# A change to a kernel

A Trainium2 kernel in Tile. Each change is traced through the code before it is run; then its result is given, and at the end why.

## The inputs

From the reference program:

~~~python
kernel_name = 'mk_seq_postln_d1_jaxref_r4_fa05a4'
~~~

The reference program's inputs, by name, type and shape:

~~~text
L0_attn_x: float32 [8, 1024, 256]
L0_attn_Wq: float32 [256, 256]
L0_attn_bq: float32 [256]
L0_attn_Wk: float32 [256, 256]
L0_attn_bk: float32 [256]
L0_attn_Wv: float32 [256, 256]
L0_attn_bv: float32 [256]
L0_attn_Wo: float32 [256, 256]
L0_attn_bo: float32 [256]
L0_ffn_router_w0: float32 [256, 32]
L0_ffn_wg0: float32 [32, 256, 128]
L0_ffn_wu0: float32 [32, 256, 128]
L0_ffn_wd0: float32 [32, 128, 256]
L0_ffn_router_w1: float32 [256, 32]
L0_ffn_wg1: float32 [32, 256, 128]
L0_ffn_wu1: float32 [32, 256, 128]
L0_ffn_wd1: float32 [32, 128, 256]
~~~

## The kernel

This version passes the check below. Parts that the changes do not touch are left out, as marked.

~~~python
from collections import defaultdict
from contextlib import ExitStack, nullcontext
import numpy as np
import concourse.bass as bass
import concourse.tile as tile
from concourse import mybir
from concourse.bass import ds, ts
from concourse.masks import make_identity
from concourse._compat import with_exitstack
F32 = mybir.dt.float32
F32R = mybir.dt.float32r
BF16 = mybir.dt.bfloat16
I32 = mybir.dt.int32
U32 = mybir.dt.uint32
AF = mybir.ActivationFunctionType
ALU = mybir.AluOpType
AX = mybir.AxisListType
P = 128
B, L, D = 8, 1024, 256
H, DH = 16, 16
E, HID, TOPK = 32, 128, 2
NG = H // 4
NTB = L // P
NT = B * NTB
NV = B * 2 * NG
CAP = B * L
BLK = 128
NBLK = B * L * TOPK // BLK + E
LEVELS = (2, 4, 6, 7, 8)
DONE = {b: (b * L * TOPK + E * (BLK - 1)) // BLK for b in LEVELS}
EARLY = ((B - 1) * L * TOPK - E * (BLK - 1)) // BLK
RUN = NBLK - E // 2
NOWHERE = 1 << 22
EPS = 1e-5
SPB = 2 * NG * NTB
NS = B * SPB
LEAD = 5
FIRST = 3
DMA = 4
MAX, TABLES, TAIL, MAKE, SCATTER, PARTS = range(6)
RATES = {"pe": (0.28, 0.7), "dve": (0.14, 0.8), "act": (0.2, 0.8), "pool": (1.25, 1.5)}
LAST_RATES = {**RATES, "dve": (0.28, 0.8)}
END_RATES = {"pe": (0.4, 0.7), "dve": (1.0, 1.0), "act": (0.3, 0.8), "pool": (1.25, 1.5)}
BLOCK_RATES = {"pe": (0.35, 0.7), "dve": (0.42, 0.8), "act": (0.4, 0.8), "pool": (0.31, 1.1)}
PINNED = True
KQ = 96
QPARTS = (0, 1, 2, 0, 1, 0)
KPARTS = (0, 0, 0, 1, 1, 2)
def bc(ap, axis, n):
    ap = ap.unsqueeze(axis)
    shape = list(ap.shape)
    shape[axis] = n
    return ap.to_broadcast(shape)
@with_exitstack
def postln_attn_moe_kernel(ctx: ExitStack, tc: tile.TileContext, x, xt, w, small, bo, wgu0, wd0, wgu1, wd1,
                           rope, out):
    nc = tc.nc
    PSUM = bass.MemoryType.PSUM
    const = ctx.enter_context(tc.tile_pool(name="const", bufs=1))
    dram = ctx.enter_context(tc.tile_pool(name="dram", bufs=1, space=bass.MemoryType.DRAM))
    xs = [dram.tile([E * CAP, D], F32, name=f"xs{g}") for g in range(2)]
    md = [dram.tile([E * CAP, 2], F32, name=f"md{g}") for g in range(2)]
    yk = [dram.tile([2 * B * L + NBLK * BLK, D], F32, name=f"yk{g}") for g in range(2)]
    yd = dram.tile([B * L, D], F32, name="yd")
    qd = [dram.tile([H, 2, 6, DH // 2, L], BF16, name=f"qd{i}") for i in range(2)]
    kd = [dram.tile([H, 2, 6, DH // 2, L], BF16, name=f"kd{i}") for i in range(2)]
    avd = [dram.tile([H, 32, L], F32, name=f"avd{i}") for i in range(2)]
    rzd = [dram.tile([P, 64], F32, name=f"rzd{i}") for i in range(2)]
    xv = x.rearrange("b l d -> (b l) d").rearrange("(t p) d -> p t d", p=P)
    ydv = yd.rearrange("(t p) d -> p t d", p=P)
    order = tc.keep_in_program_order
    def load(dst, src):
        return order(nc.sync.dma_start(dst, src))
    class InOrder:
        pinned = False
        def __init__(self, engine):
            self.engine, self.last = engine, {}
        def __getattr__(self, name):
            f = getattr(self.engine, name)
            def traced(*a, **k):
                i = f(*a, **k)
                self.last.pop("other", None)
                self.last["other"] = i.ins
                return order(i) if InOrder.pinned else i
            return traced
    pe, act, dve, gps = (InOrder(e) for e in (nc.tensor, nc.scalar, nc.vector, nc.gpsimd))
    def scatter_rows(kind, out, rows, src):
        last = [i for k, i in gps.last.items() if k != kind]
        with tc.issue_after(last[-1]) if last else nullcontext():
            ins = nc.gpsimd.indirect_dma_start(out=out[:, :], out_offset=bass.IndirectOffsetOnAxis(ap=rows, axis=0),
                                               in_=src, in_offset=None).ins
        gps.last.pop(kind, None)
        gps.last[kind] = ins
        return ins
    ident = const.tile([P, P], F32, name="ident")
    make_identity(nc, ident)
    epsc = const.tile([P, 1], F32, name="epsc")
    nc.vector.memset(epsc, EPS)
    iota_e = const.tile([P, E], F32, name="iota_e")
    nc.gpsimd.iota(iota_e, pattern=[[1, E]], base=0, channel_multiplier=0,
                   allow_small_or_imprecise_dtypes=True)
    iota_p = const.tile([P, 1], F32, name="iota_p")
    nc.gpsimd.iota(iota_p, pattern=[[1, 1]], base=0, channel_multiplier=1,
                   allow_small_or_imprecise_dtypes=True)
    count = const.tile([P, 2 * E], F32, name="count")
    nc.vector.memset(count, 0.0)
    make, attn, after, rest, final = (ExitStack() for _ in range(5))
    def pool(stack, name, bufs, side="left", **kw):
        return stack.enter_context(tc.tile_pool(name=name, bufs=bufs, side=side, **kw))
    t2, t4 = pool(rest, "t2", 3, "right"), pool(rest, "t4", 4, "right")
    t1, w4 = pool(after, "t1", 1, "right"), pool(after, "w4", 4, "right")
    a1, a2, a3 = (pool(attn, f"a{i}", i, "right") for i in (1, 2, 3))
    qs, ks, vt, free = [None] * 3, [None] * 3, [None] * 2, {}
    def ring(stack, i):
        r = pool(stack, f"ring{i}", 1, "right")
        qs[i] = r.tile([KQ + 3, 4, 512], BF16, name=f"qs{i}")
        ks[i] = r.tile([KQ + 3, 2, 4, 512], BF16, name=f"ks{i}")
    def values_of(stack, i):
        vt[i] = pool(stack, f"vt{i}", 1, "right").tile([P, NTB, H, DH + 1], F32, name=f"vt{i}")
    ring(attn, (NV - 1) % 3)
    values_of(attn, (B - 1) % 2)
    for step, what, i in ((NS - NTB, ring, (NV - 2) % 3), (NS - 2 * NTB, ring, (NV - 3) % 3),
                          (SPB * (B - 1), values_of, B % 2)):
        free[step] = ExitStack()
        what(free[step], i)
    wpool = pool(make, "wpool", 1)
    cs = wpool.tile([P, 2, L], F32, name="cs")
    wqT, wkT = ([wpool.tile([P, 2, 2, P], F32R, name=f"w{n}T{i}") for i in range(2)] for n in "qk")
    wvT = [wpool.tile([P, 2, D], F32R, name=f"wvT{i}") for i in range(2)]
    bqc = wpool.tile([P, 2], F32, name="bqc")
    bkc = wpool.tile([P, 2], F32, name="bkc")
    zero = wpool.tile([P, D], F32, name="zero")
    nowhere = wpool.tile([P, E, 2], F32, name="nowhere")
    identb = a1.tile([P, P], BF16, name="identb")
    nc.vector.tensor_copy(identb, ident)
    woT = [t1.tile([P, 2, D], F32R, name=f"woT{i}") for i in range(2)]
    wr = t1.tile([P, 2, 2 * E], F32, name="wr")
    bob = t1.tile([P, D], F32, name="bob")
    iota_k = t1.tile([P, 2], F32, name="iota_k")
    nc.gpsimd.iota(iota_k, pattern=[[1, 2]], base=0, channel_multiplier=0,
                   allow_small_or_imprecise_dtypes=True)
    onesb = t1.tile([P, P], BF16, name="onesb")
    nc.vector.memset(onesb, 1.0)
    before = t1.tile([P, P], BF16, name="before")
    nc.gpsimd.memset(before, 1.0)
    nc.gpsimd.affine_select(out=before, in_=before, compare_op=ALU.is_gt, fill=0.0, base=0,
                            pattern=[[1, P]], channel_multiplier=-1)
    iota_t = t1.tile([P, NT], F32, name="iota_t")
    nc.gpsimd.iota(iota_t, pattern=[[2 * P, NT]], base=0, channel_multiplier=2,
                   allow_small_or_imprecise_dtypes=True)
    p1 = pool(after, "p1", 3, space=PSUM)
    p2 = pool(attn, "p2", 2, space=PSUM)
    pa = pool(attn, "pa", 1, space=PSUM)
    w4k = pool(make, "w4k", 2)
    xp = pool(make, "xp", 2)
    rp = pool(make, "rp", 3)
    def ps2(name):
        return p2.tile([P, 2, 512], F32, tag="p2", name=name)
    def bank(name, dt=F32):
        return p1.tile([P, 512], dt, tag="p1", name=name)
    xin = {}
    def load_x(b, half):
        xin[b, half] = w4k.tile([P, 2, 512], F32, tag="xin", name=f"xin{b}_{half}")
        load(xin[b, half], xt[b, half])
    def split(hi, lo, src):
        nc.scalar.copy(hi, src)
        nc.vector.tensor_tensor(lo, src, hi, ALU.subtract)
    av = pa.tile([P, 512], F32, name="av")
    nc.vector.memset(av, 0.0)
    with tc.tile_pool(name="wload", bufs=1) as wl:
        wn = wl.tile([P, 4, 2, D], F32, name="wn")
        nc.scalar.dma_start(wn[:, 0:2], w[:, 0:2])
        for half in range(2):
            load_x(0, half)
        sm = wl.tile([P, 6], F32, name="sm")
        nc.scalar.dma_start(sm, small[:, 0:6])
        load(cs, rope)
        nc.scalar.dma_start(wn[:, 2:4], w[:, 2:4])
        bo1 = wl.tile([P, D], F32, name="bo1")
        load(bo1, bo.partition_broadcast(P))
        load(wr.rearrange("p c e -> p (c e)"), small[:, 6:])
        nc.vector.tensor_copy(bkc, sm[:, 0:2])
        nc.vector.tensor_copy(bqc, sm[:, 2:4])
        bvc = sm[:, 4:6]
        wof = wn[:, 3]
        for n, dst in enumerate((wkT, wqT, wvT, woT)):
            split(*(t if n >= 2 else t.rearrange("p c a m -> p c (a m)") for t in dst), wn[:, n])
        bvr = wl.tile([P, 2, P], F32, name="bvr")
        nc.vector.memset(bvr, 1.0)
        for c in range(2):
            nc.vector.tensor_scalar_mul(bvr[:, c, :], bvr[:, c, :], bvc[:, c : c + 1])
        ps = ps2("psbo")
        for c in range(2):
            nc.tensor.matmul(ps[:, 0, 0:D], bvr[:, c, :], wof[:, c, :], start=(c == 0), stop=(c == 1))
        nc.vector.tensor_tensor(bob, bo1, ps[:, 0, 0:D], ALU.add)
    for i in range(3):
        nc.gpsimd.memset(ks[i][KQ : KQ + 3], 1.0)
    for v in vt:
        nc.gpsimd.memset(v[:, :, :, DH:], 1.0)
    nc.gpsimd.memset(zero, 0.0)
    nc.gpsimd.memset(nowhere[:, :, 0], float(NOWHERE))
    nc.gpsimd.memset(nowhere[:, :, 1], 0.0)
    ptp = pool(make, "ptp", 6)
    def zeros(g, q):
        def first(a):
            return a.rearrange("(e n) d -> n e d", e=E)[0:P]
        load(first(xs[g])[:, ts(q, 8), :], bc(zero, 1, 8))
        if q == 0:
            load(first(md[g]), nowhere)
    xT, raw, pt = {}, {}, {}
    def products(out, lhs, rhs, part):
        steps = [(i, j, c) for i, j in ((0, 0), (0, 1), (1, 0)) for c in range(2)]
        for n, (i, j, c) in enumerate(steps):
            if n % part == 0:
                yield int(n > 0), dict(pe=0.64)
            pe.matmul(out, lhs(i, c), rhs(j, c), start=n == 0, stop=n == len(steps) - 1)
    def split_x(b, half, eng):
        x = xin.pop((b, half))
        hi, lo = xT[b, half] = [xp.tile([P, 2, 512], F32R, tag=f"xT{i}", name=f"xT{b}_{half}_{i}") for i in range(2)]
        for c in range(2):
            yield 1, dict(act=0.5)
            act.copy(hi[:, c, :], x[:, c, :])
        for c in range(2):
            yield 1, dict(pool=1.2)
            eng.tensor_tensor(lo[:, c, :], x[:, c, :], hi[:, c, :], ALU.subtract)
    def project_qk(b, op, half):
        r = raw[b, op, half] = rp.tile([P, 2, 512], F32, tag="raw", name=f"raw{b}_{op}_{half}")
        x = xT[b, half]
        w, bias = ((wqT, bqc), (wkT, bkc))[op]
        for a in range(2):
            yield 1, dict(bank=1)
            ps = bank(f"psqk{b}_{op}_{half}_{a}")
            yield from products(ps, lambda i, c: w[i][:, c, a, :], lambda j, c: x[j][:, c, :], 3)
            yield 0, dict(act=0.57, bank=-1)
            act.activation(r[:, a, :], ps, AF.Identity, bias=bias[:, a : a + 1])
    def project_v(b, half):
        x = xT[b, half]
        for t in (0, 2):
            yield 1, dict(bank=1)
            ps = bank(f"psv{b}_{half}_{t}").rearrange("p (t d) -> p t d", t=2)
            for k in range(2):
                yield k, {}
                yield from products(ps[:, k, :], lambda i, c: x[i][:, c, ts(t + k, P)], lambda j, c: wvT[j][:, c, :], 6)
            yield 0, dict(act=0.48, bank=-1)
            act.copy(vt[b % 2][:, ds(half * 4 + t, 2), :, 0:DH], ps.rearrange("p t (h i) -> p t h i", h=H))
    def rotate(b, op, half, eng):
        r = raw.pop((b, op, half))
        t = w4k.tile([P, 2, 512], F32, tag="rt", name=f"rt{b}_{op}_{half}")
        h, m, l = pt[b, op, half] = [ptp.tile([P, 2, 512], BF16, tag="pt", name=f"pt{b}_{op}_{half}_{i}")
                                     for i in range(3)]
        cos, sin = (cs[:, i, ts(half, 512)] for i in range(2))
        for dst, by in ((t, sin), (r, cos)):
            for a in range(2):
                yield 0, dict(pool=1.22)
                eng.tensor_tensor(dst[:, a, :], r[:, a, :], by, ALU.mult)
        for a, sign in ((0, ALU.subtract), (1, ALU.add)):
            for dst in (h, r):
                yield 0, dict(pool=1.22)
                eng.tensor_tensor(dst[:, a, :], r[:, a, :], t[:, 1 - a, :], sign)
        for dst, a, b in ((m, r, h), (r, r, h), (l, r, m)):
            yield 0, dict(pool=2.1)
            eng.tensor_tensor(dst, a, b, ALU.subtract)
    def store_parts(b, op, half, heads=range(H)):
        src = pt[b, op, half]
        dst, parts = ((qd, QPARTS), (kd, KPARTS))[op]
        rows = ds(heads.start * 8, len(heads) * 8)
        for i in sorted(range(6), key=lambda i: parts[i]):
            load(dst[b % 2][heads.start : heads.stop, half, i], src[parts[i]][rows].rearrange("p a t -> p (a t)"))
    def unit(v):
        b, i = divmod(v, 2 * NG)
        return b, *divmod(i, NG)
    def load_stack(v, op):
        b, half, g = unit(v)
        src, dst = ((qd, qs[v % 3]), (kd, ks[v % 3]))[op]
        for i in range(2) if op else (half,):
            load(dst[0:KQ, i] if op else dst[0:KQ],
                 src[b % 2][ts(g, 4), i].rearrange("h b i (a t) -> (b i a) h t", a=2))
    negm = {}
    def max_tile(m):
        v, k = divmod(m, 2 * NTB)
        t, j = divmod(k, 4)
        if k == 0:
            negm[v] = a2.tile([P, 4, NTB // 2], F32, tag="negm", name=f"negm{v}")
        ps = ps2(f"psm{v}_{k}")
        for c in range(2):
            pe.matmul(ps[:, c, :], qs[v % 3][0:KQ, j, ts(t, P)],
                      ks[v % 3][0:KQ, c, j, :], start=True, stop=True)
        dve.tensor_reduce(negm[v][:, j, t : t + 1], ps.rearrange("p a n -> p (a n)"), AX.X,
                          ALU.max, negate=True)
    def finish_max(v):
        yield 0, {}
        n = negm.pop(v)
        p = a2.tile([P, 3, 4, NTB // 2], BF16, tag="negp", name=f"negp{v}")
        yield 0, dict(dve=0.1)
        dve.tensor_copy(p[:, 0], n)
        yield 1, dict(dve=0.2)
        dve.tensor_tensor(p[:, 1], n, p[:, 0], ALU.subtract)
        dve.tensor_tensor(n, n, p[:, 0], ALU.subtract)
        yield 1, dict(dve=0.1)
        dve.tensor_tensor(p[:, 2], n, p[:, 1], ALU.subtract)
        yield 2, dict(pe=0.06, bank=1)
        ps = bank(f"psn{v}", BF16)[0:48, 0:P]
        pe.transpose(ps, p.rearrange("p s j t -> p (s j t)"), identb)
        yield 0, dict(act=0.16, bank=-1)
        nm = a2.tile([48, P], BF16, tag="nm", name=f"nm{v}")
        act.copy(nm, ps)
        load(qs[v % 3][KQ : KQ + 3].rearrange("s j (t p) -> s (j t) p", p=P), nm)
    es = {}
    def score(v, c, j, wide):
        if j == 0:
            es[v, c] = a3.tile([P, 4, 512], F32, tag="es", name=f"es{v}_{c}")
        if wide and j % 2:
            return
        n = 2 if wide else 1
        name = f"pss{v}_{c}_{j}"
        ps = ps2(name) if wide else bank(name).rearrange("p (n q) -> p n q", n=1)
        for i in range(n):
            pe.matmul(ps[:, i, :], ks[v % 3][:, c // 4, j + i, ts(c % 4, P)], qs[v % 3][:, j + i, :], start=True, stop=True)
        act.activation(es[v, c][:, j : j + n, :], ps, AF.Exp, scale=DH ** -0.5)
    def values(v, c):
        b, half, g = unit(v)
        e = es.pop((v, c))
        for j in range(4):
            pe.matmul(av[ds(32 * j, DH + 1), :], vt[b % 2][:, c, 4 * g + j, :], e[:, j, :],
                      start=(c == 0), stop=(c == NTB - 1))
    def keep_values(v, c):
        b, half, g = unit(v)
        if c == NTB - 1:
            ev = a2.tile([P, 512], F32, tag="ev", name=f"ev{v}")
            act.copy(ev, av)
            left["act"] = min(left["act"] - 0.48, 0)
            load(avd[b % 2][ts(g, 4), :, ts(half, 512)], ev)
    def inverse_std(eng, v, r, t, nb, mv):
        mean, var = mv[:, :, 0], mv[:, :, 1]
# ... lines 335 to 350 left out
    NH = NTB // 2
    S = 2 * NH
    def tail(b, half):
        nm = f"{b}_{half}"
        tiles = ds(b * NTB + half * NH, NH)
        def small(pool, shape, tag, dt=F32):
            return pool.tile(shape, dt, tag=tag, name=f"{tag}{nm}")
        side, on = (gps, "pool") if b < B - 1 else (dve, "dve")
        def cost(us):
            return {on: us * (2 if on == "pool" else 1)}
        copy, cp = (act.copy, "act") if b < B - 1 else (dve.tensor_copy, "dve")
        yield 0, {}
        src = avd[b % 2][:, :, ts(half, 512)]
        z = small(t1, [P, 64], "z")
        load(z, src[:, DH, :].rearrange("h (t n) -> h t n", n=64))
        w = small(w4, [P, 2, 512], "w4")
        for c in range(2):
            load(w[:, c, :], src[ts(c, 8), 0:DH, :])
        last = (b, half) == (B - 1, 1)
        keep = pool(final, "t2b", 1) if last else t2
        rows = small(keep, [P, NH, D], "rows")
        load(rows, xv[:, tiles, :])
        yield DMA, dict(dve=0.5)
        rz = rzd[half]
        dve.reciprocal(z, z)
        load(rz, z)
        rzb = small(w4, [P, 2, 512], "w4")
        for c in range(2):
            load(rzb[:, c, :], bc(rz.rearrange("(h t) n -> h (t n)", h=H)[ts(c, 8)], 1, DH))
        yield 1, dict(dve=1.2) if last else dict(pool=2.4)
        (dve if last else gps).tensor_tensor(rows, rows, bc(bob, 1, NH), ALU.add)
        ab = [small(w4, [P, 2, 512], "w4", F32R) for i in range(2)]
        for c in range(2):
            yield (2 * DMA, 1)[c], cost(0.6)
# ... lines 385 to 388 left out
        for c in range(2):
            yield 1, cost(0.6)
            side.tensor_tensor(ab[1][:, c, :], w[:, c, :], ab[0][:, c, :], ALU.subtract)
        st = small(t1, [P, NH, 6], "bst")
        mv = small(t1, [P, NH, 2], "mv")
        for t in (0, 2):
            yield 1, dict(bank=1)
            ps = bank(f"pso{nm}_{t}").rearrange("p (t d) -> p t d", t=2)
            for k in range(2):
                yield k, {}
                yield from products(ps[:, k, :], lambda i, c: ab[i][:, c, ts(t + k, P)], lambda j, c: woT[j][:, c, :], 6)
            yield 0, dict(dve=0.6, bank=-1)
            r = rows[:, t : t + 2, :]
# ... lines 402 to 405 left out
        for t in (0, 2):
            yield 0, dict(dve=0.2)
            for i in (t, t + 1):
                dve.bn_aggr(mv[:, i, :], st[:, i, :])
        v, r, t, nb = (small(t1, [P, NH], f"is{i}") for i in range(4))
        yield from inverse_std(dve, v, r, t, nb, mv)
        for t in range(NH):
            yield 1, dict(act=0.4)
            act.activation(rows[:, t, :], rows[:, t, :], AF.Identity, bias=nb[:, t : t + 1], scale=r[:, t : t + 1])
        load(ydv[:, tiles, :], rows)
        yT = small(w4, [P, 2, 512], "w4")
        for ic in range(2):
            yield 1, dict(pe=0.43, bank=1)
# ... lines 419 to 422 left out
            copy(yT[:, ic, :], ps)
        lg = small(t1, [P, NH, 2 * E], "lg")
        yield 1, dict(pe=0.86, bank=1)
        pl = bank(f"psl{nm}")[:, 0 : NH * 2 * E]
        for t in range(NH):
            for ic in range(2):
                pe.matmul(pl[:, ts(t, 2 * E)], yT[:, ic, ts(t, P)], wr[:, ic, :], start=(ic == 0), stop=(ic == 1))
        yield 0, {cp: 0.3, "bank": -1}
        copy(lg.rearrange("p t e -> p (t e)"), pl)
        lg = lg.rearrange("p t (g e) -> p (t g) e", g=2)
        m = small(t1, [P, S], "rm")
        yield 1, dict(dve=0.34)
        dve.tensor_reduce(m, lg, AX.X, ALU.max)
# ... lines 436 to 444 left out
        dve.tensor_tensor(lg, lg, bc(m, 2, E), ALU.mult)
        m8 = small(t1, [P, S, 8], "m8")
        i8 = small(t1, [P, S, 8], "i8", U32)
        for s0 in (0, NH):
            yield 0, dict(dve=0.41)
            for s in range(s0, s0 + NH):
                dve.max(m8[:, s, :], lg[:, s, :])
        for s0 in (0, NH):
            yield 0, dict(dve=0.41)
            for s in range(s0, s0 + NH):
                dve.max_index(i8[:, s, :], m8[:, s, :], lg[:, s, :])
        ix = small(t1, [P, NH, 2, 2], "ix")
        mt = small(keep if last else t4, [P, NH, 2, 2, 2], "mt")
        yield 1, dict(dve=0.1, pool=0.8)
        dve.tensor_copy(ix, i8[:, :, 0:2].rearrange("p (t g) k -> p t g k", g=2))
        for g in range(2):
            gps.tensor_tensor(mt[:, :, g, :, 0], bc(iota_t[:, tiles], 2, 2), bc(iota_k, 1, NH), ALU.add)
            gps.tensor_scalar_mul(mt[:, :, g, :, 1],
                                        m8[:, :, 0:2].rearrange("p (t g) k -> p t g k", g=2)[:, :, g, :], 0.5)
        oh = small(t1, [P, NH, 2, 2, E], "oh")
        yield 0, dict(dve=0.6)
        dve.tensor_tensor(oh.rearrange("p t g k e -> p (t g k) e"), bc(ix.rearrange("p t g k -> p (t g k)"), 2, E),
                          bc(iota_e, 1, 4 * NH), ALU.is_equal)
        oh = oh.rearrange("p t g k e -> p (t g) k e")
        c = small(t1, [P, NH, 2 * E], "rc", BF16)
        cum = small(t1, [P, NH + 1, 2 * E], "rcum", BF16)
        yield 1, dict(dve=0.4)
        dve.tensor_tensor(c.rearrange("p t (g e) -> p (t g) e", g=2), oh[:, :, 0, :], oh[:, :, 1, :], ALU.add)
# ... lines 473 to 482 left out
        pe.matmul(total, onesb, cum[:, NH, :], start=True, stop=True)
        r = small(t1, [P, NH, 2 * E], "rr")
        yield 0, dict(dve=0.5, bank=-1)
        dve.tensor_tensor(r, flat.rearrange("p (t e) -> p t e", t=NH), bc(count, 1, NH), ALU.add)
        dve.tensor_tensor(count, count, total, ALU.add)
        yield 1, cost(0.6)
        side.tensor_tensor(oh, oh, bc(r.rearrange("p t (g e) -> p (t g) e", g=2), 2, 2), ALU.mult)
        rk = small(t1, [P, NH * 4], "rk")
        spos = small(keep if last else t4, [P, NH * 4], "spos", I32)
        yield 1, dict(dve=0.6)
        dve.tensor_reduce(rk, oh.rearrange("p s k e -> p (s k) e"), AX.X, ALU.add)
# ... lines 494 to 500 left out
    def scatter(b, rows, mt, spos, groups):
        yield 1, {}
        for g in groups:
            for dst, name in ((xs, "rows"), (md, "meta")):
                for t in range(NH):
                    for k in range(2):
                        yield (t == 0 and k == 0), dict(pool=1.04)
                        i = (t * 2 + g) * 2 + k
                        sca = scatter_rows("rows", dst[g], spos[:, i : i + 1],
                                           rows[:, t, :] if dst is xs else mt[:, t, g, k, :])
                        tc.declare_no_dep(sca, group=f"{name}{g}", reason="each row has a slot of its own")
                        tc.add_to_no_dep_group(f"{name}{g}", sca)
# ... lines 513 to 516 left out
    upto, same = (t1.tile([E2, E2], F32, name=n) for n in ("upto", "same"))
    grp = t1.tile([E2, 2, P], F32, name="grp")
    iota_b, ind, pos = (t1.tile([E2, NBLK], F32, name=n) for n in ("iota_b", "ind", "pos"))
    base_e, round_up = (t1.tile([E2, 1], F32, name=n) for n in ("base_e", "round_up"))
    nc.gpsimd.memset(upto, 1.0)
    nc.gpsimd.affine_select(out=upto, in_=upto, compare_op=ALU.is_ge, fill=0.0, base=0,
                            pattern=[[1, E2]], channel_multiplier=-1)
    nc.gpsimd.memset(upto[0:E, E:E2], 0.0)
    nc.gpsimd.memset(grp, 0.0)
    nc.gpsimd.memset(same, 0.0)
    for g in range(2):
        nc.gpsimd.memset(grp[ts(g, E), g, :], 1.0)
        nc.gpsimd.memset(same[ts(g, E), ts(g, E)], 1.0)
    nc.gpsimd.iota(iota_b, pattern=[[1, NBLK]], base=0, channel_multiplier=0,
                   allow_small_or_imprecise_dtypes=True)
    nc.gpsimd.iota(base_e, pattern=[[1, 1]], base=0, channel_multiplier=CAP,
                   allow_small_or_imprecise_dtypes=True)
    nc.vector.tensor_scalar_add(base_e[E:E2], base_e[E:E2], float(-E * CAP))
    nc.vector.memset(round_up[0:E], 0.0)
    nc.vector.memset(round_up[E:E2], float(BLK - 1))
    table, used = {}, []
    def numbers(nm, what, src, n, row, dst):
        yield 1, dict(pe=0.5, bank=1)
        ps = bank(f"pst{nm}{what}")[:, 0 : 2 * NBLK].rearrange("p (g n) -> p g n", g=2)
        for g in range(len(dst)):
            pe.matmul(ps[:, g, 0:n], grp[:, g, :], src[:, 0:n], start=True, stop=True)
        yield 0, dict(dve=0.5, bank=-1)
        for g, (d, i) in enumerate(dst):
            dve.tensor_scalar(d, ps[row, g, i:n], *{"e": (1.0 / CAP, 0.0), "r": (1.0, 0.0), "o": (1.0, float(BLK))}[what],
                              op0=ALU.mult, op1=ALU.add)
    def tables(level):
        last = level == len(LEVELS) - 1
        cols = t1.tile([E2, 8], F32, tag="cols", name=f"cols{level}")
        cnt, nb, ends, first, off, lim = (cols[:, i : i + 1] for i in range(6))
        nbi = t1.tile([E2, 1], I32, tag="nbi", name=f"nbi{level}")
        upto_now = t1.tile([E2, 1], F32, tag=f"used{level % 2}", name=f"used{level}")
        t, i, p = (t1.tile([E2, NBLK], F32, tag=f"r{i}", name=f"r{level}_{i}") for i in range(3))
# ... lines 554 to 599 left out
            dve.tensor_tensor(pos, pos, t, ALU.subtract)
            yield 0, dict(dve=0.6)
            dve.scalar_tensor_tensor(pos, ind, float(-BLK), pos, op0=ALU.mult, op1=ALU.add)
            yield 0, dict(dve=0.6)
            dve.tensor_scalar(i, ind, base_e, None, op0=ALU.mult)
            dve.tensor_tensor(t, i, t, ALU.add)
            def places(tab, row):
                return [(tab[row, EARLY:NBLK], EARLY), (tab[row, NBLK : 2 * NBLK], 0)]
            for what, src, tab, row in (("e", i, table["br"], slice(0, 1)), ("r", t, table["br"], slice(32, 33)),
                                        ("o", pos, table["o"], slice(0, P))):
                yield from numbers(level, what, src, NBLK, row, places(tab, row))
            yield 0, dict(dve=0.2)
            dve.tensor_copy(table["run"], table["o"][0:1, RUN : 2 * NBLK : NBLK])
    todo = defaultdict(list)
    def at(step, task):
        todo[step].append(task)
    flows, now = [], [-1 << 20]
    left = defaultdict(float, bank=1)
    def flow(priority, slot, gen):
        f = [priority, slot, {}, gen]
        flows.append(f)
        flows.sort(key=lambda f: f[0])
        advance(f, max(slot, now[0]))
    def advance(f, slot):
        try:
            gap, f[2] = next(f[3])
            f[1] = slot + gap
        except StopIteration:
            flows[:] = [i for i in flows if i is not f]
    def run(slot, rates):
        now[0] = slot
        for e, (rate, most) in rates.items():
            left[e] = min(left[e] + rate, most)
        while True:
            for f in list(flows):
                need = f[2]
                if need.get("bank", 0) > 0 and f[0] > MAX and flows[0][0] == MAX:
                    continue
                if f[1] <= slot and all(left[e] > 0 for e, t in need.items() if t > 0 and (f[0] > MAX or e == "bank")):
                    for e, t in need.items():
                        left[e] -= t
                    for e in ("dve", "act"):
                        left[e] += need.get("pe", 0)
                    advance(f, slot)
                    break
            else:
                return
    def make_parts(b, op, half):
        yield from rotate(b, op, half, gps)
        yield DMA // 2, {}
        store_parts(b, op, half)
        if (b, op, half) == (B - 1, 0, 1):
            make.close()
    def make_qkv(b):
        for half in range(2):
            yield from split_x(b, half, gps)
            yield 2, {}
        for op, half in ((1, 0), (1, 1), (0, 0), (0, 1)):
            yield from project_qk(b, op, half)
            flow(PARTS, 0, make_parts(b, op, half))
            if op == 0:
                yield from project_v(b, half)
    for b in range(1, B):
        s0 = SPB * (b - 1) if b > 1 else -NTB - LEAD
        for half in range(2):
            at(s0 - 10 + half, lambda b=b, h=half: load_x(b, h))
        at(s0 - 6 * (b > 1), lambda b=b: flow(MAKE, -1 << 20, make_qkv(b)))
    for step, stack in free.items():
        at(step, stack.close)
    for v in range(2, NV):
        for op in (1, 0):
            at(NTB * (v - 2) + (FIRST if v % (2 * NG) == 0 else 0), lambda v=v, o=op: load_stack(v, o))
    for v in range(NV):
        at(NTB * v - LEAD - 1, lambda v=v: flow(MAX, 2 * (NTB * v - LEAD), finish_max(v)))
    for b in range(B):
        for half in range(2):
            step = SPB * b + NG * NTB * (half + 1) + 1
            at(step, lambda b=b, h=half, s=step: flow(TAIL, 2 * s, tail(b, h)))
    def through(gen):
        for _ in gen:
            pass
    for half in range(2):
        through(split_x(0, half, nc.vector))
    for op, half in ((1, 0), (1, 1), (0, 0), (0, 1)):
        through(project_qk(0, op, half))
        through(rotate(0, op, half, nc.gpsimd if (op, half) == (0, 1) else nc.vector))
    for half in range(2):
        through(project_v(0, half))
    for op, half, n in ((1, 0, 4), (1, 1, 4), (1, 0, H), (0, 0, 4)):
        store_parts(0, op, half, range(4) if n == 4 else range(4, H))
    for op in (1, 0):
        load_stack(0, op)
    for op, half in ((1, 1), (0, 0)):
        store_parts(0, op, half, range(4, H))
    for op in (1, 0):
        load_stack(1, op)
    store_parts(0, 0, 1)
    for i in range(8):
        g, q = divmod(i, 4)
        at(8 * i, lambda g=g, q=q: zeros(g, q))
    weights = ((wgu0, wd0), (wgu1, wd1))
    wts = [[None, None], [None, None]]
    def open_weights(stack, g, i, side):
        shape, n = (([P, E, 2, 2, HID], 2), ([P, E, D], 4))[i]
        t = wts[g][i] = pool(stack, f"we{g}_{i}", 1, side).tile(shape, F32, name=f"we{g}_{i}")
        if i == 0:
            t = t.rearrange("p e i j f -> p e (i j f)")
        return [lambda q=q: load(t[:, ts(q, n)], weights[g][i][:, ts(q, n)]) for q in range(E // n)]
    mp, ex = {}, [ExitStack() for _ in range(2)]
    st, expert, row0 = {}, {}, {}
    xload = []
    AHEAD = 4
    def registers(engine, row, g, n, top, into, after):
        with tc.issue_after(after) if after is not None else nullcontext():
            _, v = nc.values_load_multi_w_load_instructions(
                table["br"][row : row + 1, ds(g * NBLK + n, AHEAD)], engines=[engine], min_val=0, max_val=top,
                skip_runtime_bounds_check_because="the table holds no others")
        for i in range(AHEAD):
            into[g, n + i] = v[i]
    def fetch(g, n):
        if (g, n) in st:
            return
        if n % AHEAD == 0:
            registers(mybir.EngineType.SP, 32, g, n, E * CAP - BLK, row0, xload[-1] if xload and n != RUN else None)
        r0 = row0.pop((g, n))
        xb = mp[4].tile([P, D], F32, tag="xb", name=f"xb{g}_{n}")
        mb = mp[9].tile([P, 2], F32, tag="mb", name=f"mb{g}_{n}")
        for dst, src in ((xb, xs), (mb, md)):
            ld = load(dst, src[g][ds(r0, BLK), :])
            if g == 0 and n < EARLY:
                tc.declare_no_dep(ld.ins, group="late", reason="these blocks were full before")
                tc.add_to_no_dep_group("early", ld.ins)
        xload.append(ld.ins)
        st[g, n] = [xb, mb]
    def turn(g, n):
        xb, mb = st[g, n]
        ps = banks("px", f"px{g}_{n}")[:, 0 : 2 * BLK].rearrange("p (j n) -> p j n", j=2)
        for j in range(2):
            order(nc.tensor.transpose(ps[:, j, :], xb[:, j:D:2], ident))
        xbT = mp[2].tile([P, 2, BLK], F32, tag="xbT", name=f"xbT{g}_{n}")
        order(nc.vector.tensor_copy(xbT, ps))
        i = g * NBLK + n
        to = mp[9].tile([P, 1], I32, tag="to", name=f"to{g}_{n}")
        if g == 0 and n < EARLY:
            order(nc.vector.tensor_copy(to, mb[:, 0:1]))
        else:
            a = mp[2].tile([P, 1], F32, tag="a", name=f"a{g}_{n}")
            order(nc.vector.scalar_tensor_tensor(a, iota_p, table["o"][:, i : i + 1], table["far"],
                                                 op0=ALU.is_lt, op1=ALU.mult))
            order(nc.vector.tensor_tensor(a, a, mb[:, 0:1], ALU.add))
            order(nc.vector.scalar_tensor_tensor(to, iota_p, float(2 * B * L + n * BLK), a, op0=ALU.add, op1=ALU.min))
        st[g, n] = [xbT, mb, to]
    def up(g, n):
# ... lines 753 to 764 left out
        h = mp[2].tile([P, HID], F32, tag="h", name=f"h{g}_{n}")
        order(nc.scalar.activation(h, pgu[:, 0:HID], AF.Silu))
        order(nc.vector.tensor_tensor(h, h, pgu[:, HID : 2 * HID], ALU.mult))
        st[g, n].append(h)
    def turn_h(g, n):
        h = st[g, n][3]
        ps = banks("ph", f"ph{g}_{n}")[:, 0:BLK]
        order(nc.tensor.transpose(ps, h, ident))
        hT = mp[2].tile([P, BLK], F32, tag="hT", name=f"hT{g}_{n}")
        order(nc.scalar.copy(hT, ps))
        st[g, n].append(hT)
    def down(g, n):
        _, mb, to, _, hT = st.pop((g, n))
# ... lines 778 to 781 left out
        yb = mp[3].tile([P, D], F32, tag="yb", name=f"yb{g}_{n}")
# ... lines 783 to 790 left out
    BEFORE = 16
    def behind_run(g):
        return nc.values_load(table["run"][:, g : g + 1], min_val=0, max_val=BLK,
                              skip_runtime_bounds_check_because="a number of a block's rows")
    def group(g, between):
        def blocks(start, stop, between=lambda n: None):
            for n in range(start, stop + 7):
                for lag, stage in ((0, fetch), (5, up), (3, turn), (6, turn_h), (7, down)):
                    if start <= n - lag < stop:
                        stage(g, n - lag)
                between(n)
        more = []
        def also(n):
            if n == RUN - BEFORE:
                more.append(behind_run(g))
            between(n)
        blocks(0, RUN, also)
        for n in range(0):
            fetch(1, n)
        with tc.If(more[0] < BLK):
            gps.last.clear()
            blocks(RUN, NBLK)
        gps.last.clear()
        xload.clear()
    def open_tables():
        kp = pool(ctx, "kp", 1)
        table["far"] = kp.tile([P, 1], F32, name="far")
        nc.gpsimd.memset(table["far"], float(NOWHERE))
        table["br"] = kp.tile([33, 2 * NBLK], I32, name="br")
        table["run"] = kp.tile([1, 2], I32, name="run")
        table["o"] = kp.tile([P, 2 * NBLK], BF16, name="tab")
    def open_experts():
        for n in (2, 3, 4, 9):
            mp[n] = pool(ctx, f"m{n}", n)
        for i, part in enumerate(open_weights(ex[0], 0, 0, "left")):
            at(NS - 2 * SPB // NG + 2 + i, part)
    def open_down():
        for i, part in enumerate(open_weights(ex[0], 0, 1, "left")):
            at(NS - NTB + 2 + i // 2, part)
    at(SPB * (B - 1) + 1, open_tables)
# ... lines 831 to 833 left out
    def tasks(step):
        for task in todo.pop(step, []):
            task()
# ... lines 837 to 839 left out
    for step in range(-NTB - LEAD, NS + 1):
# ... lines 841 to 843 left out
        live = 0 <= step < NS
# ... lines 845 to 847 left out
        if live:
            assert c or v not in negm
            score(v, c, 0, not more)
        if more:
# ... lines 852 to 866 left out
    InOrder.pinned = False
    attn.close()
    one, own = ExitStack(), {}
    ring5 = pool(one, "ring", 5, space=PSUM)
    def banks(tag, name):
        if own:
            return own[tag].tile([P, 512], F32, tag=tag, name=name)
        return ring5.tile([P, 512], F32, tag="ring", name=name)
    parts = []
    def between(n):
        tasks(NS + 1 + n)
# ... lines 878 to 882 left out
        if n == EARLY:
            one.close()
            after.close()
            rest.close()
            for tag in ("px", "pg", "ph", "py"):
                own[tag] = pool(ctx, tag, 2, space=PSUM)
            parts.extend(open_weights(ex[1], 1, 0, "right"))
        if n > EARLY and not flows and wts[1][1] is None:
            final.close()
            parts.extend(open_weights(ex[1], 1, 1, "right"))
        if parts and n % 2:
            parts.pop(0)()
    group(0, between)
    ex[0].close()
    fp = ctx.enter_context(tc.tile_pool(name="fp", bufs=1))
    f3 = ctx.enter_context(tc.tile_pool(name="f3", bufs=6))
    f4 = ctx.enter_context(tc.tile_pool(name="f4", bufs=4))
    acc = fp.tile([P, NT, D], F32, name="acc")
    ov = out.rearrange("b l d -> (b l) d").rearrange("(t p) d -> p t d", p=P)
    CT = 2
    NF = NT // CT
    EVERY = 2.7
    LATE = NF // 2
    part = {}
    def rows_in(g, i, pool):
        if g == 0:
            load(acc[:, ts(i, CT), :], ydv[:, ts(i, CT), :])
        r = part[g, i] = pool.tile([P, CT, 2, D], F32, tag="r", name=f"r{g}_{i}")
        ld = load(r.rearrange("p t k d -> p t (k d)"),
                  yk[g][0 : 2 * B * L].rearrange("(t p k) d -> p t (k d)", p=P, k=2)[:, ts(i, CT), :])
        b = next(b for b in LEVELS if i * CT < b * NTB)
        if g and b < B:
            tc.declare_no_dep(ld.ins, group=f"behind{b}", reason="these tokens' rows are all of the blocks before")
            tc.add_to_no_dep_group(f"read{b}", ld.ins)
    def group_rows(i):
        return acc[:, ts(i, CT), :]
    def finish(i0, n):
        t0 = i0 * CT
        n *= CT
        mv = f4.tile([P, n, 2], F32, tag="mv", name=f"mvf{i0}")
        st = f4.tile([P, n, 6], F32, tag="bst", name=f"bstf{i0}")
# ... lines 924 to 929 left out
        v, r, t, nb = (f4.tile([P, n], F32, tag=f"is{k}", name=f"isf{i0}_{k}") for k in range(4))
# ... lines 931 to 936 left out
    def store(i):
        yield 0, {}
        load(ov[:, ts(i, CT), :], group_rows(i))
    S1 = now[0] + 16
    def pair(g, i, eng):
        r = part[g, i]
        paired.append((g, i))
        yield 0, dict(dve=0.6) if eng is dve else dict(pool=1.2)
        eng.tensor_tensor(r[:, :, 0, :], r[:, :, 0, :], r[:, :, 1, :], ALU.add)
    def add(g, i):
        yield 0, dict(dve=0.6)
        rows = group_rows(i)
        dve.tensor_tensor(rows, rows, part.pop((g, i))[:, :, 0, :], ALU.add)
        if g and i < LATE and i % 4 == 3:
            flow(TAIL, 0, finish(i - 3, 4))
    seq = [(1 + EVERY * i, 0, i) for i in range(NF)]
    for i in range(NF):
        b = next(b for b in LEVELS if i * CT < b * NTB)
        seq.append((max(DONE[b] + 8, EVERY * (i + 2) + 1), 1, i))
    seq = [(max(n, int(1 + EVERY * k)), g, i) for k, (n, g, i) in enumerate(sorted(seq))]
    behind = [(g, i) for n, g, i in seq if n > RUN + 5]
    paired = []
    def combine():
        for k, (n, g, i) in enumerate(seq):
            if (g, i) in behind:
                return
            yield max(0, S1 + n - now[0]), {}
            rows_in(g, i, f3)
            if k >= 2:
                yield from pair(*seq[k - 2][1:], gps)
            if k >= 3:
                yield from add(*seq[k - 3][1:])
    GROUP_RATES = {"dve": (0.75, 1.0), "act": (0.8, 1.0), "pool": (0.6, 1.3)}
    flow(MAKE, S1, combine())
    InOrder.pinned = True
    def between(n):
        run(S1 + n, GROUP_RATES)
    group(1, between)
    ex[1].close()
    fr = ctx.enter_context(tc.tile_pool(name="fr", bufs=NF - LATE))
    for g, i in behind:
        rows_in(g, i, fr)
    late = {}
    def moments(i):
        rows = group_rows(i)
        mv = late[i] = fr.tile([P, CT, 2], F32, tag="mv", name=f"mvl{i}")
        st = fr.tile([P, CT, 6], F32, tag="bst", name=f"bstl{i}")
        for j in range(CT):
            dve.bn_stats(st[:, j, :], rows[:, j, :])
        for j in range(CT):
            dve.bn_aggr(mv[:, j, :], st[:, j, :])
        act.activation(mv[:, :, 1], mv[:, :, 1], AF.Sqrt, bias=epsc)
    def norm(i):
        rows, mv = group_rows(i), late.pop(i)
        nb = fr.tile([P, CT], F32, tag="nb", name=f"nbl{i}")
        dve.reciprocal(mv[:, :, 1], mv[:, :, 1])
        dve.scalar_tensor_tensor(nb, mv[:, :, 0], -1.0, mv[:, :, 1], op0=ALU.mult, op1=ALU.mult)
        for j in range(CT):
            act.activation(rows[:, j, :], rows[:, j, :], AF.Identity, bias=nb[:, j : j + 1], scale=mv[:, j, 1:2])
    while flows:
        run(now[0] + 1, {e: (1.0, 1.0) for e in GROUP_RATES})
    for i in range(LATE, NF + 4):
        if i < NF and (1, i) not in paired:
            through(pair(1, i, gps))
        if LATE <= i - 1 < NF:
            if (1, i - 1) in part:
                through(add(1, i - 1))
            moments(i - 1)
        if LATE <= i - 2 < NF:
            norm(i - 2)
        if LATE <= i - 4:
            through(store(i - 4))
def rope_table():
    inv = np.float32(1.0) / np.float32(10000.0) ** (np.arange(0, DH, 2, dtype=np.float32) / np.float32(DH))
    freqs = np.outer(inv, np.arange(L, dtype=np.float32))
    rows = np.stack([np.cos(freqs), np.sin(freqs)], axis=1).astype(np.float32)
    return np.ascontiguousarray(np.tile(rows, (H, 1, 1)))
def kernel_arrays(inputs):
    def a(name):
        return np.asarray(inputs["L0_" + name])
    def columns(v):
        return v.reshape(H, 2, DH // 2).transpose(0, 2, 1).reshape(P, 2)
# ... lines 1019 to 1023 left out
    arrays = {
        "x": x,
        "xt": x.reshape(B, 2, 512, 2, P).transpose(0, 1, 4, 3, 2),
        "w": np.stack(w).transpose(2, 0, 1, 3),
        "small": np.concatenate([columns(a("attn_bk")), columns(a("attn_bq")), a("attn_bv").reshape(2, P).T,
                                 router.transpose(1, 0, 2, 3).reshape(P, 4 * E)], axis=1),
        "bo": a("attn_bo"),
    }
    for g in range(2):
        gu = np.stack([a(f"ffn_w{n}{g}").reshape(E, P, 2, HID) for n in "gu"], axis=1)
        arrays[f"wgu{g}"] = gu.transpose(2, 0, 1, 3, 4).reshape(P, E, 4 * HID)
        arrays[f"wd{g}"] = a(f"ffn_wd{g}").transpose(1, 0, 2)
    arrays["rope"] = rope_table()
    return {f"in_{name}": np.ascontiguousarray(v) for name, v in arrays.items()}
def kernel(**inputs):
    import concourse.bacc as _bacc
    from concourse.bass_utils import run_bass_kernel_spmd as _run
    nc = _bacc.Bacc("TRN2", target_bir_lowering=False, num_devices=1)
    arrays = kernel_arrays(inputs)
    args = [nc.dram_tensor(name, a.shape, mybir.dt.from_np(a.dtype), kind="ExternalInput").ap()
            for name, a in arrays.items()]
    args.append(nc.dram_tensor("out_0_dram", (B, L, D), F32, kind="ExternalOutput").ap())
    with tile.TileContext(nc) as tc:
        postln_attn_moe_kernel(tc, *args)
    r = _run(nc, [arrays], core_ids=[0])
    return r.results[0]["out_0_dram"]
~~~

## The check

Each version is built for the chip and then run in the instruction-level simulator with its race detector on. The run must end, and the outputs must be finite and agree with the reference within bounds. A version can fail by a data race, a semaphore race, a deadlock, NaN or inf, wrong values, a read of memory that it has not written, or a refusal by the build. The simulator fills memory that was never written with NaN and refuses most reads of bytes that still belong to an earlier tile. Tile gives a tile its slot at its first write; tiles of one tag take their slots in the order in which the code first writes them, while other ready work may be reordered; a deadlock over slots is found when the kernel is built.

## Change 1, to the kernel above

~~~diff
--- before.py
+++ after.py
@@ -167,24 +167,28 @@
         nc.vector.tensor_tensor(lo, src, hi, ALU.subtract)
     av = pa.tile([P, 512], F32, name="av")
     nc.vector.memset(av, 0.0)
-    with tc.tile_pool(name="wload", bufs=1) as wl:
-        wn = wl.tile([P, 4, 2, D], F32, name="wn")
-        nc.scalar.dma_start(wn[:, 0:2], w[:, 0:2])
-        for half in range(2):
-            load_x(0, half)
-        sm = wl.tile([P, 6], F32, name="sm")
-        nc.scalar.dma_start(sm, small[:, 0:6])
-        load(cs, rope)
-        nc.scalar.dma_start(wn[:, 2:4], w[:, 2:4])
-        bo1 = wl.tile([P, D], F32, name="bo1")
-        load(bo1, bo.partition_broadcast(P))
-        load(wr.rearrange("p c e -> p (c e)"), small[:, 6:])
-        nc.vector.tensor_copy(bkc, sm[:, 0:2])
-        nc.vector.tensor_copy(bqc, sm[:, 2:4])
+    wload = ExitStack()
+    wl = pool(wload, "wload", 1)
+    wn = wl.tile([P, 4, 2, D], F32, name="wn")
+    nc.scalar.dma_start(wn[:, 0:2], w[:, 0:2])
+    for half in range(2):
+        load_x(0, half)
+    sm = wl.tile([P, 6], F32, name="sm")
+    nc.scalar.dma_start(sm, small[:, 0:6])
+    load(cs, rope)
+    nc.scalar.dma_start(wn[:, 2:4], w[:, 2:4])
+    bo1 = wl.tile([P, D], F32, name="bo1")
+    load(bo1, bo.partition_broadcast(P))
+    load(wr.rearrange("p c e -> p (c e)"), small[:, 6:])
+    nc.vector.tensor_copy(bkc, sm[:, 0:2])
+    nc.vector.tensor_copy(bqc, sm[:, 2:4])
+    def split_weights(*which):
+        for n in which:
+            dst = (wkT, wqT, wvT, woT)[n]
+            split(*(t if n >= 2 else t.rearrange("p c a m -> p c (a m)") for t in dst), wn[:, n])
+    def output_bias():
         bvc = sm[:, 4:6]
         wof = wn[:, 3]
-        for n, dst in enumerate((wkT, wqT, wvT, woT)):
-            split(*(t if n >= 2 else t.rearrange("p c a m -> p c (a m)") for t in dst), wn[:, n])
         bvr = wl.tile([P, 2, P], F32, name="bvr")
         nc.vector.memset(bvr, 1.0)
         for c in range(2):
@@ -200,7 +204,6 @@
     nc.gpsimd.memset(zero, 0.0)
     nc.gpsimd.memset(nowhere[:, :, 0], float(NOWHERE))
     nc.gpsimd.memset(nowhere[:, :, 1], 0.0)
-    ptp = pool(make, "ptp", 6)
     def zeros(g, q):
         def first(a):
             return a.rearrange("(e n) d -> n e d", e=E)[0:P]
@@ -246,8 +249,12 @@
     def rotate(b, op, half, eng):
         r = raw.pop((b, op, half))
         t = w4k.tile([P, 2, 512], F32, tag="rt", name=f"rt{b}_{op}_{half}")
-        h, m, l = pt[b, op, half] = [ptp.tile([P, 2, 512], BF16, tag="pt", name=f"pt{b}_{op}_{half}_{i}")
-                                     for i in range(3)]
+        if b or half:
+            parts = [ptp.tile([P, 2, 512], BF16, tag="pt", name=f"pt{b}_{op}_{half}_{i}") for i in range(3)]
+        else:
+            both = [w4.tile([P, 2, 2, 512], BF16, tag="w4", name=f"pt{b}_{op}_{half}_{i}") for i in range(2)]
+            parts = [both[0][:, 0], both[0][:, 1], both[1][:, 0]]
+        h, m, l = pt[b, op, half] = parts
         cos, sin = (cs[:, i, ts(half, 512)] for i in range(2))
         for dst, by in ((t, sin), (r, cos)):
             for a in range(2):
@@ -661,7 +668,7 @@
                 yield from project_v(b, half)
     for b in range(1, B):
         s0 = SPB * (b - 1) if b > 1 else -NTB - LEAD
-        for half in range(2):
+        for half in range(2 if b > 1 else 0):
             at(s0 - 10 + half, lambda b=b, h=half: load_x(b, h))
         at(s0 - 6 * (b > 1), lambda b=b: flow(MAKE, -1 << 20, make_qkv(b)))
     for step, stack in free.items():
@@ -678,12 +685,19 @@
     def through(gen):
         for _ in gen:
             pass
+    split_weights(0, 1)
     for half in range(2):
         through(split_x(0, half, nc.vector))
-    for op, half in ((1, 0), (1, 1), (0, 0), (0, 1)):
+    for op, half in ((1, 0), (0, 0), (1, 1), (0, 1)):
         through(project_qk(0, op, half))
-        through(rotate(0, op, half, nc.gpsimd if (op, half) == (0, 1) else nc.vector))
+        through(rotate(0, op, half, nc.gpsimd if (op, half) == (0, 0) else nc.vector))
+        if (op, half) == (0, 0):
+            split_weights(2, 3)
+            output_bias()
+            wload.close()
+            ptp = pool(make, "ptp", 6)
     for half in range(2):
+        load_x(1, half)
         through(project_v(0, half))
     for op, half, n in ((1, 0, 4), (1, 1, 4), (1, 0, H), (0, 0, 4)):
         store_parts(0, op, half, range(4) if n == 4 else range(4, H))
~~~

### Trace

1. Hunks in order.
- Hunk 1: `wload` becomes an `ExitStack` holding pool `wl` (left side). The weight splits move into `split_weights`, the output bias into `output_bias`. Touched: `wn`, `sm`, `bo1`, `bvr`, the `w?T` pairs, `bob`, one "p2" PSUM tile.
- Hunk 2: the early `ptp = pool(make, "ptp", 6)` goes.
- Hunk 3: `rotate` takes its parts for b=0, half=0 from two "w4" tiles `[P, 2, 2, 512]` BF16 instead of three "pt" tiles.
- Hunk 4: the scheduled `load_x` for b=1 goes.
- Hunk 5: in the prologue, splits 0 and 1 come first; the projection order is (1,0),(0,0),(1,1),(0,1); gpsimd rotates (0,0); splits 2 and 3, the bias, `wload.close()` and `ptp` follow (0,0); `load_x(1, half)` comes before each `project_v(0, half)`.

2. Names. Does `output_bias` hold everything it needs? The context lines after `nc.vector.memset(bvr, 1.0)` keep eight spaces of indentation: the `bvr` scaling, `ps = ps2("psbo")`, the two matmuls and the `bob` add. They fall inside the new function, after the local `bvc = sm[:, 4:6]` and `wof = wn[:, 3]`. Both `wn` and `sm` come from `wl`, which is open at the call and closed only in the next statement. The function is called once, so `bob` is written under its own name before any tail reads it.

3. Weights before use. `split_weights(0, 1)` indexes the tuple `(wkT, wqT, wvT, woT)`, giving wkT from `wn[:, 0]` and wqT from `wn[:, 1]`, the same pairing as the former `enumerate`. The rearrange is kept for n < 2. `project_qk(0, 1, 0)` reads wkT and bkc, and `project_qk(0, 0, 0)` reads wqT and bqc; all four are traced earlier. wvT and woT are written in `split_weights(2, 3)` after trip (0,0). The first reader of wvT is `project_v(0, 0)`, after the whole loop; woT's first reader is a tail at step 33. Every read follows its write in trace order, so Tile gives it a dependency.

4. Is `ptp` bound when `rotate` reads it? `rotate` is a generator, and its body runs inside `through`. Trip 1, (op 1, half 0): `if b or half` is false, so the w4 branch runs. Trip 2, (0,0): w4 again, then `ptp` is assigned. Trip 3, (1,1): half is 1, ptp exists. Trip 4, (0,1): the same. Batches b ≥ 1 come later. The inner loop `for dst, a, b in ...` rebinds b, but only after the test and after the key `pt[b, op, half]` is stored. The binding closes by the loop order.

5. Pool nesting. Left stack: const, wpool, w4k, xp, rp, then wload. Between its opening and `wload.close()` no other SBUF pool is printed as opened; tiles from w4k, xp, rp and w4 come from pools already open. So wload is on top when closed, and ptp takes its place. `make.close()` later unwinds ptp, rp, xp, w4k, wpool, the former order. wload and ptp never coexist, as before, and wload's tiles keep their shapes, so the peak does not grow. ptp's first writes may land on bytes of `wn` or `bvr`; all reads of those are traced before the close, and slot releases order them under Tile.

6. The w4 tiles. Bytes per partition: 2·2·512·2 = 4096 against 2·512·4 = 4096 for the tag's other tiles, so the slot size holds. `w4` has 4 slots in `after`, opened at the top. Trip 1 takes two, trip 2 takes two, exactly four. Could a fifth request wait on something behind it? The next w4 tile is in `tail(0, 0)`, started at SPB·0 + 32 + 1 = 33. The readers of the four tiles are stores: `store_parts(0, 1, 0)` in two calls, and `store_parts(0, 0, 0)` for heads 0–3 and 4–15, all in the prologue. None of them needs a tail, so release precedes the request without a cycle.

7. Shapes and written bytes. h = `both[0][:, 0]`, m = `both[0][:, 1]`, l = `both[1][:, 0]`, each `[P, 2, 512]`. `both[1][:, 1]` is never written; is it read? `store_parts` reads only `src[parts[i]]` with indices 0, 1, 2, the three views, so no. The view's `rearrange("p a t -> p (a t)")` merges contiguous 512-element rows, and partitions come from dim 0. h, m and l occupy disjoint halves, and each is written in full (h in two a-slices) before the store.

8. ptp slots in the prologue. Now (1,1) takes three and (0,1) three: six of six with no wait. Batch 1's makes need slots released by `store_parts(0, 1, 1)` and `store_parts(0, 0, 1)`, both traced in the prologue. No request sits ahead of the store that releases it.

9. "raw" and "rt". raw has 3 slots: trip 4's tile waits for the rotation of an earlier trip. rt has 2 slots: trip 3 needs trip 1's or trip 2's tile back, and trip 4 needs one that an earlier trip has released. Trip 2's gpsimd work depends on its own projection and `cs`, never on trip 4. The engine swap keeps all operands in SBUF: raw, t, cs and the w4 tiles, legal for gpsimd, which has no PSUM access by the Trainium skill's PSUM page. Projections still leave PSUM through `act.activation`.

10. The moved loads. "xin" has 2 slots. (0,0) and (0,1) were popped and read by both `split_x` calls before the projections. `load_x(1, 0)` enters the ordered SP queue before the stores and waits for the readers of xin(0,0): scalar copies and vector subtracts, fed only by earlier loads. No later SP transfer feeds them, so the queue cannot block itself. `make_qkv(1)`, started at step −13 with `s0 - 6 * (b > 1)`, finds `xin[1, 0]` and `xin[1, 1]` set. For b ≥ 2 the range is still 2. The step runner around the loop is partly left out; with fewer entries in `todo` it pops less, and the printed `todo.pop(step, [])` tolerates that.

11. PSUM. `psbo` is one p2 tile, evacuated by the `bob` add; p1 banks rotate as before. Two groups never share a tile, and start/stop flags are unchanged. The weights' `nc.scalar` transfers are traced before the copies that read them.

12. Weighing. Values are the same arithmetic in another order of issue, and hi/lo pairs are formed as before. The riskiest new access is the rotated parts of half 0 living in w4 slots that tail reuses; it closes by `store_parts` of all heads preceding the step-33 tail. Second is ptp over wload's bytes, closed by `wload.close()` after `output_bias()`. No fault was found; the forecast is a pass.

Verdict before the run: it passes the check (chance of passing: 90 in 100).

### Result

The version passed the check.

## Why change 1 passed

A near version deadlocked:

~~~text
DeadlockException: Deadlock detected!
Tile pt0_1_1_0_329 (needed by I-335, InstTensorTensor from kernel.py::266) is waiting for a slot of tag 'w4' of pool 'w4' (bufs=4); all of that tag's slots are held by pt0_0_0_0_298, pt0_0_0_1_299, pt0_1_0_0_263, pt0_1_0_1_264.
If the tiles on a line above must be live at the same time, raise bufs= for their tag or give some of them another tag.
  line 1060, in kernel: with tile.TileContext(nc) as tc:
~~~

From that version to this one:

~~~diff
--- before.py
+++ after.py
@@ -250,5 +250,5 @@
         r = raw.pop((b, op, half))
         t = w4k.tile([P, 2, 512], F32, tag="rt", name=f"rt{b}_{op}_{half}")
-        if b:
+        if b or half:
             parts = [ptp.tile([P, 2, 512], BF16, tag="pt", name=f"pt{b}_{op}_{half}_{i}") for i in range(3)]
         else:
@@ -691,10 +691,10 @@
     for op, half in ((1, 0), (0, 0), (1, 1), (0, 1)):
         through(project_qk(0, op, half))
+        through(rotate(0, op, half, nc.gpsimd if (op, half) == (0, 0) else nc.vector))
         if (op, half) == (0, 0):
             split_weights(2, 3)
-        through(rotate(0, op, half, nc.gpsimd if (op, half) == (0, 0) else nc.vector))
-    output_bias()
-    wload.close()
-    ptp = pool(make, "ptp", 6)
+            output_bias()
+            wload.close()
+            ptp = pool(make, "ptp", 6)
     for half in range(2):
         load_x(1, half)
~~~

The easiest break is the `w4` tag, which has four slots. In `rotate`, `if b or half` sends only half 0 of batch 0 there. That is two tiles for (1,0) and two for (0,0), exactly four. Halves (1,1) and (0,1) take six `pt` tiles from `ptp`, which has six slots. `ptp` must be bound before trip 3, so `ptp = pool(make, "ptp", 6)` now runs inside the loop after (0,0), once `wload.close()` has run.

The near version tested `if b:`, so (1,1) asked for a fifth `w4` tile. The message names `pt0_1_1_0` as waiting and the two tiles each of (0,0) and (1,0) as holders. Their release could not come first. Stores go through `load`, which keeps program order on the sync queue, and the list is `((1, 0, 4), (1, 1, 4), (1, 0, H), (0, 0, 4))`. The last store of (1,0) and both stores of (0,0) stand behind the first store of (1,1), which reads the tile that was waiting. The message shows the slot wait and the holders; the path through the store order is read from the code.

The deciding rule, from the message and the code: a tag's next tile needs a slot whose release does not lie behind that tile's own use.

The trace in hindsight. The forecast was right. Step 6 decided it: four slots, four prologue tiles, and the next request only in the tail at step 33, after every store of half 0. Step 8 did the same count for `ptp`, six of six, and step 4 checked that `ptp` is bound before trip 3. Checked against the code, one sentence of step 11 is false: "Two groups never share a tile" does not hold, because `project_v` runs two start/stop groups, one after the other, in the halves `ps[:, k, :]` of one bank tile. The change leaves those lines as they were, so the forecast does not suffer. Step 6 names only the stores as readers of the four tiles, though `rotate` itself also reads h and m, in the prologue as well. The trace did not name the store order in which (1,1) stands ahead of the last (1,0) store, which is what makes a fifth `w4` tile fatal. Step 10 left part of the step runner unseen and said so. The pass settles, for the simulator, the slot reuse of steps 5, 6, 8 and 9; nothing was run on a chip.

To carry over. When tiles are moved to a shared tag, count that tag's requests up to the first release. Then check that the releasing transfers do not stand, on a queue kept in program order, behind one that reads a tile still waiting for a slot.
